# Four fused conditional residual layers as a hand-synchronised five-engine software pipeline over eight groups of four batches

A Trainium2 kernel in raw Bass, reviewed for correctness before it was run.

## The reference

~~~python
import numpy as np
import jax
import jax.numpy as jnp
def _softmax(x, axis=-1):
    return jax.nn.softmax(x, axis=axis)
def _gelu(x):
    return jax.nn.gelu(x, approximate=True)
def _silu(x):
    return jax.nn.silu(x)
def _sigmoid(x):
    return jax.nn.sigmoid(x)
def _layernorm(x, axis=-1, eps=1e-05):
    m = jnp.mean(x, axis=axis, keepdims=True)
    v = jnp.var(x, axis=axis, keepdims=True)
    return (x - m) / jnp.sqrt(v + eps)
def _scatter_add(tgt, idx, src, axis=0):
    return tgt.at[idx].add(src)
def _segment_sum(src, seg, n):
    return jax.ops.segment_sum(src, seg, n)
kernel_name = 'mk_cond_resid_d4_seqx_r8_7d1d31'
def setup_inputs(seed: int=0):
    np.random.seed(seed)
    _w = jnp.asarray
    def _rec_inputs():
        import jax
        import jax.numpy as jnp
        _rk = jax.random.key(seed)
        x = -0.0003929 + 0.9999 * jax.random.normal(jax.random.fold_in(_rk, 1), (32, 128, 128), jnp.float32)
        _lenS = 128 - jax.random.randint(jax.random.fold_in(_rk, 7), (32,), 0, max(1, 128 // 4) + 1, jnp.int32)
        _lenS2 = 128 - jax.random.randint(jax.random.fold_in(_rk, 8), (32,), 0, max(1, 128 // 4) + 1, jnp.int32)
        itok_B_0_7 = jax.random.randint(jax.random.fold_in(_rk, 11), (32,), 0, 8, jnp.int32)
        itok_B_0_2 = jax.random.randint(jax.random.fold_in(_rk, 12), (32,), 0, 3, jnp.int32)
        itok_B_0_6 = jax.random.randint(jax.random.fold_in(_rk, 13), (32,), 0, 7, jnp.int32)
        fside_BxSxS_0 = 4.13588e-05 + 0.999923 * jax.random.normal(jax.random.fold_in(_rk, 14), (32, 128, 128), jnp.float32)
        itok_B_0_5 = jax.random.randint(jax.random.fold_in(_rk, 15), (32,), 0, 6, jnp.int32)
        return (x, itok_B_0_7, itok_B_0_2, itok_B_0_6, fside_BxSxS_0, itok_B_0_5)
    x, itok_B_0_7, itok_B_0_2, itok_B_0_6, fside_BxSxS_0, itok_B_0_5 = _rec_inputs()
    def _L0_cond_setup():
        import jax, jax.numpy as jnp
        import numpy as np
        S, O, H = (8, 128, 128)
        B, N = (32, 64)
        key = jax.random.key(seed)
        k1, k2, k3, k4 = jax.random.split(key, 4)
        x = jax.random.normal(k1, (B, N, H), dtype=jnp.float32)
        subject_id = jax.random.randint(k2, (B,), 0, S)
        wbound = jnp.sqrt(2.0 / 6.0) * jnp.sqrt(3.0 / H)
        weight = jax.random.uniform(k3, (S, O, H), minval=-wbound, maxval=wbound, dtype=jnp.float32)
        bbound = 1.0 / jnp.sqrt(H)
        bias = jax.random.uniform(k4, (S, O), minval=-bbound, maxval=bbound, dtype=jnp.float32)
        return {'x': x, 'subject_id': subject_id, 'weight': weight, 'bias': bias}
    _L0_cond_all = _L0_cond_setup()
    _L0_cond_in = {k: v for k, v in _L0_cond_all.items() if k in ('weight', 'bias')}
    del _L0_cond_all
    def _L1_cond_setup():
        import jax, jax.numpy as jnp
        import numpy as np
        B, S, D, F, E = (8, 256, 128, 512, 5)
        def _dense(x, wi_, wo_):
            return jax.nn.relu(x @ wi_) @ wo_
        key = jax.random.key(seed)
        ks = jax.random.split(key, 9)
        sc = 0.02
        return {'hidden_states': jax.random.normal(ks[0], (B, S, D), jnp.float32), 'type_label': jax.random.randint(ks[1], (B,), 0, E, jnp.int32), 'wi': jax.random.normal(ks[2], (E, D, F), jnp.float32) * sc, 'wo': jax.random.normal(ks[3], (E, F, D), jnp.float32) * sc, 'swi': jax.random.normal(ks[4], (2, D, F), jnp.float32) * sc, 'swo': jax.random.normal(ks[5], (2, F, D), jnp.float32) * sc, 'g1': jax.random.normal(ks[6], (3 * D, D), jnp.float32) * sc, 'g2': jax.random.normal(ks[7], (D, 3), jnp.float32) * sc}
    _L1_cond_all = _L1_cond_setup()
    _L1_cond_in = {k: v for k, v in _L1_cond_all.items() if k in ('wi', 'wo', 'swi', 'swo', 'g1', 'g2')}
    del _L1_cond_all
    def _L2_cond_setup():
        import jax, jax.numpy as jnp
        import numpy as np
        N_PROFILES = 8
        HIDDEN = 128
        BOTTLENECK = 128
        EPS = 1e-05
        key = jax.random.key(seed)
        ks = jax.random.split(key, 8)
        B, S, H, K, P = (16, 256, HIDDEN, BOTTLENECK, N_PROFILES)
        down_w = jax.random.normal(ks[0], (P, H, K), dtype=jnp.float32) * (1.0 / np.sqrt(H))
        down_b = jax.random.normal(ks[1], (P, K), dtype=jnp.float32) * 0.01
        up_w = jax.random.normal(ks[2], (P, K, H), dtype=jnp.float32) * (1.0 / np.sqrt(K))
        up_b = jax.random.normal(ks[3], (P, H), dtype=jnp.float32) * 0.01
        ln_g = jnp.ones((P, H), dtype=jnp.float32)
        ln_b = jnp.zeros((P, H), dtype=jnp.float32)
        hidden = jax.random.normal(ks[4], (B, S, H), dtype=jnp.float32)
        profile_ids = jax.random.randint(ks[5], (B,), 0, P)
        return {'hidden': hidden, 'profile_ids': profile_ids, 'down_w': down_w, 'down_b': down_b, 'up_w': up_w, 'up_b': up_b, 'ln_g': ln_g, 'ln_b': ln_b}
    _L2_cond_all = _L2_cond_setup()
    _L2_cond_in = {k: v for k, v in _L2_cond_all.items() if k in ('down_w', 'down_b', 'up_w', 'up_b', 'ln_g', 'ln_b')}
    del _L2_cond_all
    def _L3_cond_setup():
        import jax, jax.numpy as jnp
        import numpy as np
        B, S, D = (8, 128, 128)
        NUM_STAGES = 6
        key = jax.random.key(seed)
        k1, k2, k3, k4, k5 = jax.random.split(key, 5)
        return {'query': jax.random.normal(k1, (B, S, D), dtype=jnp.float32), 'key': jax.random.normal(k2, (B, S, D), dtype=jnp.float32), 'value': jax.random.normal(k3, (B, S, D), dtype=jnp.float32), 'braak_embed': jax.random.normal(k4, (NUM_STAGES, D), dtype=jnp.float32), 'braak_stages': jax.random.randint(k5, (B,), 0, NUM_STAGES, dtype=jnp.int64)}
    _L3_cond_all = _L3_cond_setup()
    _L3_cond_in = {k: v for k, v in _L3_cond_all.items() if k in ('braak_embed',)}
    del _L3_cond_all
    return {'x': x, 'itok_B_0_7': itok_B_0_7, 'itok_B_0_2': itok_B_0_2, 'itok_B_0_6': itok_B_0_6, 'fside_BxSxS_0': fside_BxSxS_0, 'itok_B_0_5': itok_B_0_5, 'L0_cond_weight': _L0_cond_in['weight'], 'L0_cond_bias': _L0_cond_in['bias'], 'L1_cond_wi': _L1_cond_in['wi'], 'L1_cond_wo': _L1_cond_in['wo'], 'L1_cond_swi': _L1_cond_in['swi'], 'L1_cond_swo': _L1_cond_in['swo'], 'L1_cond_g1': _L1_cond_in['g1'], 'L1_cond_g2': _L1_cond_in['g2'], 'L2_cond_down_w': _L2_cond_in['down_w'], 'L2_cond_down_b': _L2_cond_in['down_b'], 'L2_cond_up_w': _L2_cond_in['up_w'], 'L2_cond_up_b': _L2_cond_in['up_b'], 'L2_cond_ln_g': _L2_cond_in['ln_g'], 'L2_cond_ln_b': _L2_cond_in['ln_b'], 'L3_cond_braak_embed': _L3_cond_in['braak_embed']}
def reference(x, itok_B_0_7, itok_B_0_2, itok_B_0_6, fside_BxSxS_0, itok_B_0_5, L0_cond_weight, L0_cond_bias, L1_cond_wi, L1_cond_wo, L1_cond_swi, L1_cond_swo, L1_cond_g1, L1_cond_g2, L2_cond_down_w, L2_cond_down_b, L2_cond_up_w, L2_cond_up_b, L2_cond_ln_g, L2_cond_ln_b, L3_cond_braak_embed):
    import jax
    import jax.numpy as jnp
    def _L0_cond_ref(x, subject_id, weight, bias):
        import jax, jax.numpy as jnp
        import numpy as np
        S, O, H = (8, 128, 128)
        B, N = (32, 64)
        W = weight[subject_id]
        b = bias[subject_id]
        y = jnp.einsum('bnh,boh->bno', x, W) + b[:, None, :]
        return y
    def _L1_cond_ref(hidden_states, type_label, wi, wo, swi, swo, g1, g2):
        import jax, jax.numpy as jnp
        import numpy as np
        B, S, D, F, E = (8, 256, 128, 512, 5)
        def _dense(x, wi_, wo_):
            return jax.nn.relu(x @ wi_) @ wo_
        x = hidden_states
        s0 = _dense(x, swi[0], swo[0])
        s1 = _dense(x, swi[1], swo[1])
        wi_sel = wi[type_label]
        wo_sel = wo[type_label]
        h = jax.nn.relu(jnp.einsum('bsd,bdf->bsf', x, wi_sel))
        eo = jnp.einsum('bsf,bfd->bsd', h, wo_sel)
        gate_in = jnp.concatenate([eo[:, 0], s0[:, 0], s1[:, 0]], axis=-1)
        w = jax.nn.softmax(jax.nn.relu(gate_in @ g1) @ g2, axis=-1)
        w = w[:, :, None, None]
        return eo * w[:, 0] + s0 * w[:, 1] + s1 * w[:, 2]
    def _L2_cond_ref(hidden, profile_ids, down_w, down_b, up_w, up_b, ln_g, ln_b):
        import jax, jax.numpy as jnp
        import numpy as np
        N_PROFILES = 8
        HIDDEN = 128
        BOTTLENECK = 128
        EPS = 1e-05
        Wd = down_w[profile_ids]
        bd = down_b[profile_ids][:, None]
        Wu = up_w[profile_ids]
        bu = up_b[profile_ids][:, None]
        g = ln_g[profile_ids][:, None]
        b = ln_b[profile_ids][:, None]
        z = jax.nn.relu(jnp.einsum('bsh,bhk->bsk', hidden, Wd) + bd)
        y = hidden + jnp.einsum('bsk,bkh->bsh', z, Wu) + bu
        mu = jnp.mean(y, axis=-1, keepdims=True)
        var = jnp.mean(jnp.square(y - mu), axis=-1, keepdims=True)
        return (y - mu) * jax.lax.rsqrt(var + EPS) * g + b
    def _L3_cond_ref(query, key, value, braak_embed, braak_stages):
        import jax, jax.numpy as jnp
        import numpy as np
        B, S, D = (8, 128, 128)
        NUM_STAGES = 6
        bias = braak_embed[braak_stages][..., None]
        q = query + bias
        attn = jnp.einsum('bsd,btd->bst', q, key)
        attn = jax.nn.softmax(attn, axis=-1)
        return jnp.einsum('bst,btd->bsd', attn, value)
    x = x + _L0_cond_ref(x, itok_B_0_7, L0_cond_weight, L0_cond_bias)
    x = x + _L1_cond_ref(x, itok_B_0_2, L1_cond_wi, L1_cond_wo, L1_cond_swi, L1_cond_swo, L1_cond_g1, L1_cond_g2)
    x = x + _L2_cond_ref(x, itok_B_0_6, L2_cond_down_w, L2_cond_down_b, L2_cond_up_w, L2_cond_up_b, L2_cond_ln_g, L2_cond_ln_b)
    x = x + _L3_cond_ref(x, fside_BxSxS_0, fside_BxSxS_0, L3_cond_braak_embed, itok_B_0_5)
    return x
_drawn_inputs = setup_inputs
def setup_inputs(seed=0):
    import zlib
    import numpy as np
    out = dict(_drawn_inputs(seed))
    spreads = {'L2_cond_ln_g': (1.0, 0.2), 'L2_cond_ln_b': (0.0, 0.1)}
    factors = {'L1_cond_g1': 8.0, 'L1_cond_g2': 8.0, 'L2_cond_down_b': 8.0, 'L2_cond_up_b': 8.0}
    for name, (base, spread) in spreads.items():
        noise = np.random.default_rng([zlib.crc32(name.encode()), seed]).standard_normal(out[name].shape)
        drawn = base * np.exp(spread * noise) if base else spread * noise
        out[name] = jnp.asarray(drawn.astype(out[name].dtype))
    for name, factor in factors.items():
        out[name] = (out[name] * factor).astype(out[name].dtype)
    return out
~~~

## The kernel

A first version; none has passed the check yet.

The kernel runs all four conditional residual layers on chip. It handles 32 batches as eight groups of four, and each slot overlaps the prep of group i+1, the MLP of group i, the gating and adapter of group i-1, and the attention of group i-2. Large MLP products are split into float32r high and low parts, so three fast matmuls recover close to fp32 accuracy. Per-batch weights are selected by DMA with loaded indices, and biases become per-partition columns through a one-hot matmul. Semaphores alone order the five engines, with slots 2 to 7 in a hardware loop.

~~~python
from contextlib import ExitStack
import concourse.bass as bass
from concourse import mybir
F32 = mybir.dt.float32
F32R = mybir.dt.float32r
I32 = mybir.dt.int32
ALU = mybir.AluOpType
ACT = mybir.ActivationFunctionType
AX = mybir.AxisListType
GB = 4
UNITS = 12
NSH = 8
EPS = 1e-5
RSQRT_MAGIC = float(0x5F3759DF)
NEWTON = 3
LN_STEPS = 3 + 3 * NEWTON
WRAP_FIRST, WRAP_LAST = 2, 7
def after(eng, sem, count):
    if isinstance(count, int) and count <= 0:
        return
    eng.wait_ge(sem, count)
class Slot:
    def __init__(self, i, p, h, prep, mlp, prev, attn):
        self.i, self.p, self.h = i, p, h
        self.prep = prep
        self.mlp = mlp
        self.prev = prev
        self.attn = attn
def run_slots(eng, body, before_slot=None):
    for i, flags in ((-1, (1, 0, 0, 0)), (0, (1, 1, 0, 0)), (1, (1, 1, 1, 0))):
        if before_slot:
            before_slot(i)
        body(Slot(i, i % 2, i // 2, *flags))
    with eng.Fori(WRAP_FIRST // 2, (WRAP_LAST + 1) // 2) as pair:
        for p in range(2):
            body(Slot(pair * 2 + p, p, pair, 1, 1, 1, 1))
    body(Slot(8, 0, 4, 0, 0, 1, 1))
    body(Slot(9, 1, 4, 0, 0, 0, 1))
def build(nc, x, id7, id2, id6, side, id5, w0, b0, wi, wo, swi, swo, g1, g2,
          down_w, down_b, up_w, up_b, ln_g, ln_b, embed, out):
    B, N, D = x.shape
    E, _, F = wi.shape
    P0, P2, P3 = w0.shape[0], down_w.shape[0], embed.shape[0]
    FC = F // D
    W = GB * N
    NG = B // GB
    RAW = F + FC * D
    assert N == D == 128 and W == 512 and FC == 4 and NG == 8
    with ExitStack() as ctx:
        def sb(name, shape, dt=F32):
            return ctx.enter_context(nc.sbuf_tensor(name, shape, dt))
        def sem(name):
            return ctx.enter_context(nc.semaphore(name))
        shared = sb("shared", [128, 2, 2, RAW], F32R)
        experts = sb("experts", [128, E, 2, RAW], F32R)
        w0_table = sb("w0_table", [128, P0, 128])
        ln_table = sb("ln_table", [128, 3, P2, 128])
        columns = sb("columns", [128, 3, B])
        g1_sb = sb("g1_sb", [128, 3, 128])
        g2_sb = sb("g2_sb", [128, 3])
        ident = sb("ident", [128, 128])
        ones = sb("ones", [128, 128])
        ids = sb("ids", [1, 4, B], I32)
        stage = sb("stage", [128, 2, RAW])
        w0_raw = sb("w0_raw", [128, P0, 128])
        ids_rows = sb("ids_rows", [P0, 3, B], I32)
        row_i = sb("row_i", [P0, 1], I32)
        row_f = sb("row_f", [P0, 1])
        onehot = sb("onehot", [P0, 3, B])
        bias_rows = sb("bias_rows", [P0, 3, 128])
        esel = sb("esel", [128, GB, 2, RAW], F32R)
        w0_sel = sb("w0_sel", [128, GB, 128])
        wd_sel = sb("wd_sel", [128, GB, 128])
        wu_sel = sb("wu_sel", [128, GB, 128])
        b0_sel = sb("b0_sel", [128, GB])
        bd_sel = sb("bd_sel", [128, GB])
        em_sel = sb("em_sel", [128, GB])
        xin = sb("xin", [128, 2, GB, 128])
        keys = sb("keys", [128, 2, GB, 128])
        xT = sb("xT", [128, W])
        x1T = sb("x1T", [128, 2, W])
        x1h = sb("x1h", [128, 2, W], F32R)
        x1l = sb("x1l", [128, 2, W], F32R)
        hid_hi = sb("hid_hi", [128, 4, W], F32R)
        hid_lo = sb("hid_lo", [128, 4, W], F32R)
        acc_sb = sb("acc_sb", [128, 2, 3, W])
        gprod = sb("gprod", [128, GB, 3])
        gmax = sb("gmax", [128, GB])
        gsub = sb("gsub", [128, GB, 3])
        gexp = sb("gexp", [128, GB, 3])
        gsum = sb("gsum", [128, GB])
        grec = sb("grec", [128, GB])
        gate = sb("gate", [128, GB, 3])
        x2T = sb("x2T", [128, W])
        x2n = sb("x2n", [128, W])
        x2b = sb("x2b", [128, W])
        zT = sb("zT", [128, W])
        y = sb("y", [128, W])
        stats = sb("stats", [128, GB, 6])
        meanvar = sb("meanvar", [128, GB, 2])
        var = sb("var", [128, GB])
        half = sb("half", [128, GB], I32)
        rstd = sb("rstd", [128, GB])
        nt = sb("nt", [128, 2, GB])
        yn = sb("yn", [128, W])
        yg = sb("yg", [128, W])
        x3 = sb("x3", [128, W])
        qT = sb("qT", [128, W])
        kT = sb("kT", [128, W])
        negmax = sb("negmax", [128, GB])
        probs = sb("probs", [128, W])
        psums = sb("psums", [128, GB])
        prec = sb("prec", [128, GB])
        pT = sb("pT", [128, W])
        o_sb = sb("o_sb", [128, W])
        hid_ps = [ctx.enter_context(nc.psum_tensor(f"hid_ps{n}", [128, W], F32)) for n in range(3)]
        acc_ps = [ctx.enter_context(nc.psum_tensor(f"acc_ps{n}", [128, W], F32)) for n in range(3)]
        misc = [ctx.enter_context(nc.psum_tensor(f"misc{n}", [128, W], F32)) for n in range(2)]
        ids_in = sem("ids_in")
        idrows_in = sem("idrows_in")
        w0_in = sem("w0_in")
        gates_in = sem("gates_in")
        lntab_in = sem("lntab_in")
        stage_in = [sem("stage_in0"), sem("stage_in1")]
        consts = sem("consts")
        w0t_done = sem("w0t_done")
        w0tab_ready = sem("w0tab_ready")
        rowf_ready = sem("rowf_ready")
        onehot_ready = sem("onehot_ready")
        cols_done = sem("cols_done")
        cols_ready = sem("cols_ready")
        tab_hi = sem("tab_hi")
        tab_lo = sem("tab_lo")
        x_in = [sem("x_in0"), sem("x_in1")]
        k_in = [sem("k_in0"), sem("k_in1")]
        w0_sel_in = sem("w0_sel_in")
        l2w_in = sem("l2w_in")
        esel_in = [sem(f"esel_in{b}") for b in range(GB)]
        stored = sem("stored")
        hid_done = sem("hid_done")
        out_done = sem("out_done")
        kt_done, xt_done, g1_done, x3t_done = sem("kt_done"), sem("xt_done"), sem("g1_done"), sem("x3t_done")
        g2_done, qk_done, l0_done, pt_done = sem("g2_done"), sem("qk_done"), sem("l0_done"), sem("pt_done")
        x2n_done, z_done, pv_done, y_done = sem("x2n_done"), sem("z_done"), sem("pv_done"), sem("y_done")
        hi_ready = sem("hi_ready")
        acc_ready = sem("acc_ready")
        kt_ready, xt_ready, qt_ready = sem("kt_ready"), sem("xt_ready"), sem("qt_ready")
        gexp_ready, probs_ready, x1h_ready = sem("gexp_ready"), sem("probs_ready"), sem("x1h_ready")
        pt_ready, x2n_ready, zt_ready = sem("pt_ready"), sem("x2n_ready"), sem("zt_ready")
        lo_ready = sem("lo_ready")
        gprod_ready, gmax_ready, gsub_ready = sem("gprod_ready"), sem("gmax_ready"), sem("gsub_ready")
        gate_steps, mixed = sem("gate_steps"), sem("mixed")
        negmax_ready, x1_ready, prec_ready = sem("negmax_ready"), sem("x1_ready"), sem("prec_ready")
        o_ready, y_ready = sem("o_ready"), sem("y_ready")
        stats_ready, meanvar_ready = sem("stats_ready"), sem("meanvar_ready")
        ln_steps, yn_ready = sem("ln_steps"), sem("yn_ready")
        b0_sel_ready, bd_sel_ready, em_sel_ready = sem("b0_sel_ready"), sem("bd_sel_ready"), sem("em_sel_ready")
        yg_steps, x3_ready = sem("yg_steps"), sem("x3_ready")
        x1l_ready, x2b_ready = sem("x1l_ready"), sem("x2b_ready")
        block = ctx.enter_context(nc.Block())
        def cols(t, b):
            return t[:, b * 128:(b + 1) * 128]
        TABLES = [(shared[:, e], swi[e], swo[e]) for e in range(2)] + \
                 [(experts[:, e], wi[e], wo[e]) for e in range(E)]
        @block.sync
        def _(sp):
            for n, t in enumerate((id7, id2, id6, id5)):
                sp.dma_start(ids[0:1, n, :], t.rearrange("(a b) -> a b", a=1)).then_inc(ids_in, 16)
            sp.dma_start(w0_raw[:, :, :], w0.rearrange("s o h -> o s h")).then_inc(w0_in, 16)
            def load_x(g, p):
                first = (g * GB) % B
                sp.dma_start(xin[:, p], x[bass.ds(first, GB)].rearrange("b n d -> n b d")).then_inc(x_in[p], 16)
            def load_w0(g):
                for b in range(GB):
                    who = sp.value_load(ids[0:1, 0, bass.ds((g * GB + b) % B, 1)], min_val=0, max_val=P0 - 1)
                    sp.dma_start(w0_sel[:, b, :], w0_table[:, bass.ds(who, 1), :]).then_inc(w0_sel_in, 16)
            def load_stage(n):
                if n >= 2:
                    sp.wait_ge(tab_lo, n - 1)
                sp.dma_start(stage[:, n % 2, 0:F], TABLES[n][1]).then_inc(stage_in[n % 2], 16)
                sp.dma_start(stage[:, n % 2, F:RAW].rearrange("p (c d) -> p c d", c=FC),
                             TABLES[n][2].rearrange("(c p) d -> p c d", p=128)).then_inc(stage_in[n % 2], 16)
            load_x(0, 0)
            for n, (t, rows) in enumerate(((id7, P0), (id6, P2), (id5, P3))):
                sp.dma_start(ids_rows[0:rows, n, :], t.partition_broadcast(rows)).then_inc(idrows_in, 16)
            for n, (t, rows) in enumerate(((b0, P0), (down_b, P2), (embed, P3))):
                sp.dma_start(bias_rows[0:rows, n, :], t).then_inc(idrows_in, 16)
            load_stage(0)
            load_stage(1)
            sp.wait_ge(ids_in, 64)
            sp.wait_ge(w0tab_ready, 2)
            load_w0(0)
            for n, t in enumerate((up_b, ln_g, ln_b)):
                sp.dma_start(ln_table[:, n], t.partition_broadcast(128)).then_inc(lntab_in, 16)
            sp.dma_start(g1_sb[:, :, :], g1.rearrange("(c p) j -> p c j", p=128)).then_inc(gates_in, 16)
            sp.dma_start(g2_sb[:, :], g2).then_inc(gates_in, 16)
            for n in range(2, 2 + E):
                load_stage(n)
            def slot(s):
                i, p, h = s.i, s.p, s.h
                if s.prev:
                    after(sp, y_done, i - 1)
                    for b in range(GB):
                        who = sp.value_load(ids[0:1, 2, bass.ds(i * GB - GB + b, 1)], min_val=0, max_val=P2 - 1)
                        sp.dma_start(wd_sel[:, b, :], down_w[bass.ds(who, 1)].rearrange("s h k -> (s h) k")).then_inc(l2w_in, 16)
                        sp.dma_start(wu_sel[:, b, :], up_w[bass.ds(who, 1)].rearrange("s k h -> (s k) h")).then_inc(l2w_in, 16)
                if s.mlp:
                    for b in range(GB):
                        after(sp, out_done, i * UNITS - GB + b + 1)
                        who = sp.value_load(ids[0:1, 1, bass.ds(i * GB + b, 1)], min_val=0, max_val=E - 1)
                        sp.dma_start(esel[:, b].rearrange("p t f -> p (t f)").bitcast(F32),
                                     experts[:, bass.ds(who, 1)].rearrange("p e t f -> p (e t f)").bitcast(F32)).then_inc(esel_in[b], 16)
                if s.prev:
                    after(sp, pv_done, i - 2)
                    sp.dma_start(keys[:, 1 - p], side[bass.ds(i * GB - GB, GB)].rearrange("b n d -> n b d")).then_inc(k_in[1 - p], 16)
                if s.prep:
                    after(sp, xt_done, i + 1)
                    load_x(i + 2, p)
                    after(sp, l0_done, i + 2)
                    load_w0(i + 2)
                if s.attn:
                    after(sp, o_ready, i - 1)
                    sp.dma_start(out[bass.ds(i * GB - 2 * GB, GB)].rearrange("b n d -> n b d"),
                                 o_sb[:, :].rearrange("n (b d) -> n b d", b=GB)).then_inc(stored, 16)
            def tables_first(i):
                if i == 0:
                    sp.wait_ge(tab_lo, 2 + E)
            run_slots(sp, slot, tables_first)
            sp.wait_ge(x_in[0], 16 * (NG // 2 + 1))
            sp.wait_ge(x_in[1], 16 * (NG // 2 + 1))
            sp.wait_ge(w0_sel_in, 16 * GB * (NG + 2))
            sp.wait_ge(stored, 16 * NG)
        @block.tensor
        def _(pe):
            def transposes(bank, src, done):
                for b in range(GB):
                    mm = pe.transpose(cols(bank, b), src(b), ident[:, :])
                mm.then_inc(done, 1)
            pe.wait_ge(consts, 3)
            pe.wait_ge(w0_in, 16)
            for half_ in range(2):
                transposes(misc[half_], lambda b: w0_raw[:, half_ * GB + b, :], w0t_done)
            pe.wait_ge(idrows_in, 96)
            pe.wait_ge(onehot_ready, 1)
            for n, rows in enumerate((P0, P2, P3)):
                mm = pe.matmul(hid_ps[0][:, n * B:(n + 1) * B], bias_rows[0:rows, n, :], onehot[0:rows, n, :],
                               start=True, stop=True)
            mm.then_inc(cols_done, 1)
            pe.wait_ge(w0tab_ready, 2)
            def hidden(k, s):
                i, p = s.i, s.p
                bank = hid_ps[k % 3]
                if k == 0:
                    pe.wait_ge(x1h_ready, i + 1)
                    pe.wait_ge(x1l_ready, i + 1)
                    if isinstance(i, int) and i == 0:
                        pe.wait_ge(cols_ready, 1)
                after(pe, lo_ready, i * UNITS + k - 2)
                if k < NSH:
                    e, c = k // FC, k % FC
                    if isinstance(i, int) and i == 0 and c == 0:
                        pe.wait_ge(tab_lo, e + 1)
                    w_hi, w_lo = cols(shared[:, e, 0], c), cols(shared[:, e, 1], c)
                    pe.matmul(bank[:, :], w_hi, x1h[:, p], start=True, stop=False)
                    pe.matmul(bank[:, :], w_lo, x1h[:, p], start=False, stop=False)
                    mm = pe.matmul(bank[:, :], w_hi, x1l[:, p], start=False, stop=True)
                else:
                    b = k - NSH
                    pe.wait_ge(esel_in[b], i * 16 + 16)
                    xh, xl = cols(x1h[:, p], b), cols(x1l[:, p], b)
                    for c in range(FC):
                        w_hi, w_lo = cols(esel[:, b, 0], c), cols(esel[:, b, 1], c)
                        pe.matmul(cols(bank, c), w_hi, xh, start=True, stop=False)
                        pe.matmul(cols(bank, c), w_lo, xh, start=False, stop=False)
                        mm = pe.matmul(cols(bank, c), w_hi, xl, start=False, stop=True)
                mm.then_inc(hid_done, 1)
            def output(k, i):
                pe.wait_ge(lo_ready, i * UNITS + k + 1)
                h_hi, h_lo = hid_hi[:, k % 4], hid_lo[:, k % 4]
                if k < NSH:
                    e, c = k // FC, k % FC
                    if c == 0:
                        after(pe, acc_ready, i * 3 - 2 + e)
                    w_hi, w_lo = cols(shared[:, e, 0], FC + c), cols(shared[:, e, 1], FC + c)
                    pe.matmul(acc_ps[e][:, :], w_hi, h_hi, start=(c == 0), stop=False)
                    pe.matmul(acc_ps[e][:, :], w_lo, h_hi, start=False, stop=False)
                    mm = pe.matmul(acc_ps[e][:, :], w_hi, h_lo, start=False, stop=(c == FC - 1))
                else:
                    b = k - NSH
                    if b == 0:
                        after(pe, acc_ready, i * 3)
                    o = cols(acc_ps[2], b)
                    for c in range(FC):
                        w_hi, w_lo = cols(esel[:, b, 0], FC + c), cols(esel[:, b, 1], FC + c)
                        pe.matmul(o, w_hi, cols(h_hi, c), start=(c == 0), stop=False)
                        pe.matmul(o, w_lo, cols(h_hi, c), start=False, stop=False)
                        mm = pe.matmul(o, w_hi, cols(h_lo, c), start=False, stop=(c == FC - 1))
                mm.then_inc(out_done, 1)
            def piece(t, s):
                i, p, h = s.i, s.p, s.h
                bank = misc[t % 2]
                if t == 0 and s.attn:
                    pe.wait_ge(k_in[p], h * 16)
                    after(pe, o_ready, i - 2)
                    transposes(bank, lambda b: keys[:, p, b, :], kt_done)
                if t == 1 and s.prep:
                    pe.wait_ge(x_in[1 - p], (h + 1 + p) * 16)
                    after(pe, y_ready, i - 1)
                    transposes(bank, lambda b: xin[:, 1 - p, b, :], xt_done)
                if t == 2 and s.prev:
                    if isinstance(i, int) and i == 1:
                        pe.wait_ge(gates_in, 32)
                    pe.wait_ge(acc_ready, i * 3)
                    after(pe, kt_ready, i - 2 + 1)
                    for n, a in enumerate((2, 0, 1)):
                        tok0 = acc_sb[:, 1 - p, a].rearrange("d (b n) -> d b n", b=GB)[:, :, 0]
                        mm = pe.matmul(bank[:, 0:GB], g1_sb[:, n, :], tok0, start=(n == 0), stop=(n == 2))
                    mm.then_inc(g1_done, 1)
                if t == 3 and s.attn:
                    pe.wait_ge(x3_ready, i - 1)
                    after(pe, xt_ready, i + 2) if s.prep else None
                    transposes(bank, lambda b: cols(x3, b), x3t_done)
                if t == 4 and s.prev:
                    pe.wait_ge(gprod_ready, i)
                    mm = pe.matmul(bank[:, 0:GB * 3], ones[:, :], gprod[:, :, :].rearrange("j b k -> j (b k)"),
                                   start=True, stop=True)
                    mm.then_inc(g2_done, 1)
                if t == 5 and s.attn:
                    pe.wait_ge(qt_ready, i - 1)
                    pe.wait_ge(kt_ready, i - 1)
                    for b in range(GB):
                        mm = pe.matmul(cols(bank, b), cols(qT, b), cols(kT, b), start=True, stop=True)
                    mm.then_inc(qk_done, 1)
                if t == 6 and s.prep:
                    pe.wait_ge(xt_ready, i + 2)
                    pe.wait_ge(w0_sel_in, (i + 2) * (16 * GB))
                    if s.prev:
                        pe.wait_ge(gsub_ready, i)
                    for b in range(GB):
                        mm = pe.matmul(cols(bank, b), w0_sel[:, b, :], cols(xT, b), start=True, stop=True)
                    mm.then_inc(l0_done, 1)
                if t == 7 and s.attn:
                    pe.wait_ge(probs_ready, i - 1)
                    transposes(bank, lambda b: cols(probs, b), pt_done)
                if t == 8 and s.prev:
                    pe.wait_ge(mixed, i * 3)
                    if s.prep:
                        pe.wait_ge(x1_ready, i + 2)
                    transposes(bank, lambda b: cols(x2T, b), x2n_done)
                if t == 9 and s.prev:
                    pe.wait_ge(l2w_in, i * (32 * GB))
                    if s.attn:
                        pe.wait_ge(pt_ready, i - 1)
                    for b in range(GB):
                        mm = pe.matmul(cols(bank, b), wd_sel[:, b, :], cols(x2T, b), start=True, stop=True)
                    mm.then_inc(z_done, 1)
                if t == 10 and s.attn:
                    pe.wait_ge(pt_ready, i - 1)
                    if s.prev:
                        pe.wait_ge(x2n_ready, i)
                    for b in range(GB):
                        mm = pe.matmul(cols(bank, b), cols(pT, b), keys[:, p, b, :], start=True, stop=True)
                    mm.then_inc(pv_done, 1)
                if t == 11 and s.prev:
                    pe.wait_ge(zt_ready, i)
                    for b in range(GB):
                        mm = pe.matmul(cols(bank, b), cols(zT, b), wu_sel[:, b, :], start=True, stop=True)
                    mm.then_inc(y_done, 1)
            def slot(s):
                for t in range(UNITS):
                    if s.mlp:
                        hidden(t, s)
                    if t >= 2 and s.mlp:
                        output(t - 2, s.i)
                    if t < 2 and s.prev:
                        output(t + UNITS - 2, s.i - 1)
                    piece(t, s)
            run_slots(pe, slot)
        @block.scalar
        def _(act):
            for half_ in range(2):
                act.wait_ge(w0t_done, half_ + 1)
                act.activation(w0_table[:, half_ * GB:(half_ + 1) * GB, :].rearrange("p s o -> p (s o)"),
                               misc[half_][:, :], ACT.Copy).then_inc(w0tab_ready, 1)
            def table_hi(n):
                act.wait_ge(stage_in[n % 2], 32 * (n // 2 + 1))
                act.activation(TABLES[n][0][:, 0], stage[:, n % 2], ACT.Copy).then_inc(tab_hi, 1)
            def setup(i):
                if i == -1:
                    table_hi(0)
                    table_hi(1)
                if i == 0:
                    for n in range(2, 2 + E):
                        table_hi(n)
            def slot(s):
                i, p = s.i, s.p
                def relu_hi(k):
                    act.wait_ge(hid_done, i * UNITS + k + 1)
                    after(act, out_done, i * UNITS + k - 3)
                    act.activation(hid_hi[:, k % 4], hid_ps[k % 3][:, :], ACT.Relu).then_inc(hi_ready, 1)
                def acc_out(a, g, q):
                    act.wait_ge(out_done, g * UNITS + (FC, 2 * FC, UNITS)[a])
                    if a == 0:
                        after(act, mixed, g * 3 - 3)
                    act.activation(acc_sb[:, q, a], acc_ps[a][:, :], ACT.Copy).then_inc(acc_ready, 1)
                for t in range(UNITS):
                    if s.mlp:
                        relu_hi(t)
                    if t == 0 and s.attn:
                        act.wait_ge(kt_done, i - 1)
                        after(act, qk_done, i - 2)
                        act.activation(kT[:, :], misc[0][:, :], ACT.Copy).then_inc(kt_ready, 1)
                    if t == 1 and s.prev:
                        acc_out(2, i - 1, 1 - p)
                    if t == 1 and s.prep:
                        act.wait_ge(xt_done, i + 2)
                        after(act, x1_ready, i + 1)
                        act.activation(xT[:, :], misc[1][:, :], ACT.Copy).then_inc(xt_ready, 1)
                    if t == 3 and s.attn:
                        act.wait_ge(x3t_done, i - 1)
                        act.wait_ge(em_sel_ready, i - 1)
                        for b in range(GB):
                            op = act.activation(cols(qT, b), cols(misc[1], b), ACT.Identity, bias=em_sel[:, b:b + 1])
                        op.then_inc(qt_ready, 1)
                    if t == 5 and s.prev:
                        act.wait_ge(gsub_ready, i)
                        act.activation(gexp[:, :, :], gsub[:, :, :], ACT.Exp).then_inc(gexp_ready, 1)
                    if t == 5 and s.mlp:
                        acc_out(0, i, p)
                    if t == 6 and s.attn:
                        act.wait_ge(negmax_ready, i - 1)
                        for b in range(GB):
                            op = act.activation(cols(probs, b), cols(misc[1], b), ACT.Exp, bias=negmax[:, b:b + 1],
                                                accum_out=psums[:, b:b + 1])
                        op.then_inc(probs_ready, 1)
                    if t == 7 and s.prep:
                        act.wait_ge(x1_ready, i + 2)
                        act.activation(x1h[:, 1 - p], x1T[:, 1 - p], ACT.Copy).then_inc(x1h_ready, 1)
                    if t == 7 and s.attn:
                        act.wait_ge(pt_done, i - 1)
                        act.activation(pT[:, :], misc[1][:, :], ACT.Copy).then_inc(pt_ready, 1)
                    if t == 8 and s.prev:
                        act.wait_ge(x2n_done, i)
                        after(act, x3_ready, i - 1)
                        act.activation(x2n[:, :], misc[0][:, :], ACT.Copy).then_inc(x2n_ready, 1)
                    if t == 9 and s.mlp:
                        acc_out(1, i, p)
                    if t == 9 and s.prev:
                        act.wait_ge(z_done, i)
                        act.wait_ge(bd_sel_ready, i)
                        after(act, y_done, i - 1)
                        for b in range(GB):
                            op = act.activation(cols(zT, b), cols(misc[1], b), ACT.Relu, bias=bd_sel[:, b:b + 1])
                        op.then_inc(zt_ready, 1)
            run_slots(act, slot, setup)
        @block.vector
        def _(dve):
            dve.wait_ge(consts, 4)
            dve.tensor_copy(row_f[:, :], row_i[:, :]).then_inc(rowf_ready, 1)
            dve.wait_ge(rowf_ready, 1)
            dve.wait_ge(idrows_in, 96)
            for n, rows in enumerate((P0, P2, P3)):
                op = dve.tensor_scalar(onehot[0:rows, n, :], ids_rows[0:rows, n, :], row_f[0:rows, :], None, ALU.is_equal)
            op.then_inc(onehot_ready, 1)
            dve.wait_ge(cols_done, 1)
            dve.tensor_copy(columns[:, :, :].rearrange("p n b -> p (n b)"), hid_ps[0][:, 0:3 * B]).then_inc(cols_ready, 1)
            def table_lo(n):
                dve.wait_ge(tab_hi, n + 1)
                dve.tensor_tensor(TABLES[n][0][:, 1], stage[:, n % 2], TABLES[n][0][:, 0].bitcast(F32),
                                  ALU.subtract).then_inc(tab_lo, 1)
            def setup(i):
                if i == -1:
                    table_lo(0)
                    table_lo(1)
                if i == 0:
                    for n in range(2, 2 + E):
                        table_lo(n)
            def per_batch(a):
                return a.unsqueeze(2).broadcast_to([128, GB, 3])
            def ln_rstd(g):
                n = [0]
                def chained(op):
                    op.then_inc(ln_steps, 1)
                    n[0] += 1
                    dve.wait_ge(ln_steps, g * LN_STEPS + n[0])
                dve.wait_ge(meanvar_ready, g + 1)
                chained(dve.tensor_scalar(var[:, :], meanvar[:, :, 1], EPS, None, ALU.add))
                chained(dve.tensor_scalar(half[:, :], var[:, :].bitcast(I32), 1, None, ALU.arith_shift_right))
                chained(dve.tensor_scalar(rstd[:, :].bitcast(I32), half[:, :], -1.0, RSQRT_MAGIC, ALU.mult, ALU.add))
                for _ in range(NEWTON):
                    chained(dve.tensor_tensor(nt[:, 0], rstd[:, :], rstd[:, :], ALU.mult))
                    chained(dve.scalar_tensor_tensor(out=nt[:, 1], in0=nt[:, 0], scalar=-0.5, in1=var[:, :],
                                                     op0=ALU.mult, op1=ALU.mult))
                    chained(dve.scalar_tensor_tensor(out=rstd[:, :], in0=nt[:, 1], scalar=1.5, in1=rstd[:, :],
                                                     op0=ALU.add, op1=ALU.mult))
            def slot(s):
                i, p = s.i, s.p
                def relu_lo(k):
                    dve.wait_ge(hi_ready, i * UNITS + k + 1)
                    dve.scalar_tensor_tensor(out=hid_lo[:, k % 4], in0=hid_ps[k % 3][:, :], scalar=0.0,
                                             in1=hid_hi[:, k % 4].bitcast(F32), op0=ALU.max, op1=ALU.subtract).then_inc(lo_ready, 1)
                def mix(n):
                    src = x1T[:, 1 - p] if n == 0 else x2T[:, :]
                    for b in range(GB):
                        op = dve.scalar_tensor_tensor(out=cols(x2T, b), in0=cols(acc_sb[:, 1 - p, (2, 0, 1)[n]], b),
                                                      scalar=gate[:, b, n:n + 1], in1=cols(src, b), op0=ALU.mult, op1=ALU.add)
                    op.then_inc(mixed, 1)
                for t in range(UNITS):
                    if s.mlp:
                        relu_lo(t)
                    if t == 0 and s.attn:
                        for b in range(GB):
                            if b == 0:
                                dve.wait_ge(stats_ready, i - 1)
                            op = dve.bn_aggr(meanvar[:, b, :], stats[:, b, :])
                        op.then_inc(meanvar_ready, 1)
                        ln_rstd(i - 2)
                    if t == 1 and s.attn:
                        after(dve, x3_ready, i - 2)
                        for b in range(GB):
                            op = dve.tensor_scalar(cols(yn, b), cols(y, b), meanvar[:, b, 0:1], rstd[:, b:b + 1],
                                                   ALU.subtract, ALU.mult)
                        op.then_inc(yn_ready, 1)
                    if t == 2 and s.prev:
                        dve.wait_ge(g1_done, i)
                        after(dve, g2_done, i - 1)
                        dve.scalar_tensor_tensor(out=gprod[:, :, :], in0=per_batch(misc[0][:, 0:GB]), scalar=0.0,
                                                 in1=g2_sb[:, :].unsqueeze(1).broadcast_to([128, GB, 3]),
                                                 op0=ALU.max, op1=ALU.mult).then_inc(gprod_ready, 1)
                    if t == 4 and s.prev:
                        dve.wait_ge(g2_done, i)
                        logits = misc[0][:, 0:GB * 3].rearrange("p (b k) -> p b k", b=GB)
                        dve.tensor_reduce(gmax[:, :], logits, AX.X, ALU.max).then_inc(gmax_ready, 1)
                        dve.wait_ge(gmax_ready, i)
                        dve.tensor_tensor(gsub[:, :, :], logits, per_batch(gmax[:, :]), ALU.subtract).then_inc(gsub_ready, 1)
                    if t == 5 and s.attn:
                        dve.wait_ge(qk_done, i - 1)
                        dve.tensor_reduce(negmax[:, :], misc[1][:, :].rearrange("p (b n) -> p b n", b=GB), AX.X, ALU.max,
                                          negate=True).then_inc(negmax_ready, 1)
                    if t == 5 and s.prev:
                        dve.wait_ge(gexp_ready, i)
                        dve.tensor_reduce(gsum[:, :], gexp[:, :, :], AX.X, ALU.add).then_inc(gate_steps, 1)
                        dve.wait_ge(gate_steps, i * 3 - 2)
                        dve.reciprocal(grec[:, :], gsum[:, :]).then_inc(gate_steps, 1)
                        dve.wait_ge(gate_steps, i * 3 - 1)
                        dve.tensor_tensor(gate[:, :, :], gexp[:, :, :], per_batch(grec[:, :]), ALU.mult).then_inc(gate_steps, 1)
                        dve.wait_ge(gate_steps, i * 3)
                        dve.wait_ge(acc_ready, i * 3)
                        after(dve, z_done, i - 1)
                        mix(0)
                    if t == 6 and s.prep:
                        dve.wait_ge(l0_done, i + 2)
                        dve.wait_ge(b0_sel_ready, i + 2)
                        for b in range(GB):
                            op = dve.scalar_tensor_tensor(out=cols(x1T[:, 1 - p], b), in0=cols(misc[0], b),
                                                          scalar=b0_sel[:, b:b + 1], in1=cols(xT, b), op0=ALU.add, op1=ALU.add)
                        op.then_inc(x1_ready, 1)
                    if t == 6 and s.prev:
                        dve.wait_ge(mixed, i * 3 - 2)
                        mix(1)
                    if t == 7 and s.prev:
                        dve.wait_ge(mixed, i * 3 - 1)
                        mix(2)
                    if t == 7 and s.attn:
                        dve.wait_ge(probs_ready, i - 1)
                        dve.reciprocal(prec[:, :], psums[:, :]).then_inc(prec_ready, 1)
                    if t == 10 and s.attn:
                        dve.wait_ge(pv_done, i - 1)
                        dve.wait_ge(prec_ready, i - 1)
                        after(dve, stored, i * 16 - 32)
                        for b in range(GB):
                            op = dve.scalar_tensor_tensor(out=cols(o_sb, b), in0=cols(misc[0], b), scalar=prec[:, b:b + 1],
                                                          in1=cols(x3, b), op0=ALU.mult, op1=ALU.add)
                        op.then_inc(o_ready, 1)
                    if t == 11 and s.prev:
                        dve.wait_ge(y_done, i)
                        dve.wait_ge(x2b_ready, i)
                        dve.tensor_tensor(y[:, :], misc[1][:, :], x2b[:, :], ALU.add).then_inc(y_ready, 1)
                        dve.wait_ge(y_ready, i)
                        for b in range(GB):
                            op = dve.bn_stats(stats[:, b, :], cols(y, b))
                        op.then_inc(stats_ready, 1)
            run_slots(dve, slot, setup)
        @block.gpsimd
        def _(pool):
            pool.memset(ones[:, :], 1.0).then_inc(consts, 1)
            pool.memset(ident[:, :], 0.0).then_inc(consts, 1)
            pool.wait_ge(consts, 2)
            pool.affine_select(out=ident[:, :], in_=ident[:, :], compare_op=ALU.not_equal, fill=1.0,
                               base=0, pattern=[[-1, 128]], channel_multiplier=1).then_inc(consts, 1)
            pool.iota(row_i[:, :], [[0, 1]], base=0, channel_multiplier=1).then_inc(consts, 1)
            pool.wait_ge(cols_ready, 1)
            pool.wait_ge(ids_in, 64)
            pool.wait_ge(lntab_in, 48)
            def ln_row(n, g, b):
                who = pool.value_load(ids[0:1, 2, bass.ds(g * GB + b, 1)], min_val=0, max_val=P2 - 1)
                return [ln_table[:, m, bass.ds(who, 1), :].rearrange("p s d -> p (s d)") for m in n]
            def slot(s):
                i, p = s.i, s.p
                if s.attn:
                    after(pool, qt_ready, i - 2)
                    pool.tensor_copy(em_sel[:, :], columns[:, 2, bass.ds(i * GB - 2 * GB, GB)]).then_inc(em_sel_ready, 1)
                if s.prep:
                    after(pool, x1_ready, i + 1)
                    pool.tensor_copy(b0_sel[:, :], columns[:, 0, bass.ds((i * GB + GB) % B, GB)]).then_inc(b0_sel_ready, 1)
                if s.prev:
                    after(pool, zt_ready, i - 1)
                    pool.tensor_copy(bd_sel[:, :], columns[:, 1, bass.ds(i * GB - GB, GB)]).then_inc(bd_sel_ready, 1)
                if s.attn:
                    pool.wait_ge(yn_ready, i - 1)
                    after(pool, o_ready, i - 2)
                    rows = [ln_row((1, 2), i - 2, b) for b in range(GB)]
                    for b in range(GB):
                        op = pool.tensor_tensor(cols(yg, b), cols(yn, b), rows[b][0], ALU.mult)
                    op.then_inc(yg_steps, 1)
                    pool.wait_ge(yg_steps, i * 2 - 3)
                    for b in range(GB):
                        op = pool.tensor_tensor(cols(yg, b), cols(yg, b), rows[b][1], ALU.add)
                    op.then_inc(yg_steps, 1)
                    pool.wait_ge(yg_steps, i * 2 - 2)
                    pool.tensor_tensor(x3[:, :], yg[:, :], x2n[:, :], ALU.add).then_inc(x3_ready, 1)
                if s.prep:
                    pool.wait_ge(x1h_ready, i + 2)
                    pool.tensor_tensor(x1l[:, 1 - p], x1T[:, 1 - p], x1h[:, 1 - p].bitcast(F32),
                                       ALU.subtract).then_inc(x1l_ready, 1)
                if s.prev:
                    pool.wait_ge(x2n_ready, i)
                    after(pool, y_ready, i - 1)
                    rows = [ln_row((0,), i - 1, b) for b in range(GB)]
                    for b in range(GB):
                        op = pool.tensor_tensor(cols(x2b, b), cols(x2n, b), rows[b][0], ALU.add)
                    op.then_inc(x2b_ready, 1)
            run_slots(pool, slot)
_INS = ["x", "itok_B_0_7", "itok_B_0_2", "itok_B_0_6", "fside_BxSxS_0", "itok_B_0_5",
        "L0_cond_weight", "L0_cond_bias", "L1_cond_wi", "L1_cond_wo", "L1_cond_swi", "L1_cond_swo",
        "L1_cond_g1", "L1_cond_g2", "L2_cond_down_w", "L2_cond_down_b", "L2_cond_up_w", "L2_cond_up_b",
        "L2_cond_ln_g", "L2_cond_ln_b", "L3_cond_braak_embed"]
def kernel(**inputs):
    import numpy as _np
    import concourse.bacc as _bacc
    from concourse import mybir as _mybir
    from concourse.bass_utils import run_bass_kernel_spmd as _run
    nc = _bacc.Bacc("TRN2", target_bir_lowering=False, num_devices=1)
    arrays, args = {}, []
    for name in _INS:
        a = _np.ascontiguousarray(inputs[name])
        arrays[f"in_{name}_dram"] = a
        args.append(nc.dram_tensor(f"in_{name}_dram", a.shape, _mybir.dt.from_np(a.dtype), kind="ExternalInput").ap())
    shape = inputs["x"].shape
    args.append(nc.dram_tensor("out_0_dram", shape, _mybir.dt.float32, kind="ExternalOutput").ap())
    build(nc, *args)
    r = _run(nc, [arrays], core_ids=[0])
    return r.results[0]["out_0_dram"]
~~~

## The check

The check is the build for the chip, then a run in the instruction-level simulator with its race detector on. The run must end, and the outputs must be finite and agree with the reference within bounds. The ways it can end:

A. it passes
B. a data race: two accesses to the same memory (SBUF, PSUM or DRAM) that nothing orders, a PSUM bank conflict among them
C. a semaphore race: a wait that different increments can meet, or an increment or clear that is not ordered with a wait and can change what the wait sees
D. deadlock or hang: instructions wait on each other for ever, whether the build finds the cycle, the simulator stops, or the run times out
E. NaN or inf turns up in an output or on the way
F. wrong values: finite, but they differ from the reference by more than the check allows
G. a read of memory that was never written or still holds another tile's data, or an access out of bounds
H. the build refuses the kernel: no space, an operand or instruction that the hardware rules do not allow, or a check of the builder such as low-precision accumulation
I. the chip stops the program with an error

## The review, before the run

**Space.** The SBUF tensors add up to about 209,400 bytes per partition, against about 212,990 usable. PSUM uses 3+3+2 = 8 banks. Both fit, SBUF narrowly.

**Hidden banks and hid_hi/hid_lo.** For unit u = 12i+k, `after(pe, lo_ready, i * UNITS + k - 2)` frees bank u%3 after unit u-3 was read. `after(act, out_done, i * UNITS + k - 3)` frees slot u%4 after output u-4. Both are exact.

**acc_ps and acc_sb.** The copy of accumulator a for group g brings `acc_ready` to 3g+a+1. The waits `i * 3 - 2 + e` and `i * 3` match that. Reuse of acc_sb waits for `mixed` at 3(g-1), which is correct. Interleaved start flags never hit an open group: each shared accumulator owns a bank, and each expert group closes before the next starts.

**misc banks.** Even pieces chain through kt, gprod, gsub, x1, x2n and o. Odd pieces chain through xt, qt, probs, pt, zt and y. The edge slots (-1, 0, 1, 8, 9) were checked separately. For example, slot 8 piece 3 follows the slot 7 read of `y` through `yn_ready` and `x3_ready`.

**DMA counts.**
- `x_in` gets five loads per parity, and `(h + 1 + p) * 16` gives 16, 16, 32, 32 from slot -1 on.
- `k_in` reaches 64 by slots 8 and 9.
- `w0_sel_in` ends at 640 and `l2w_in` grows by 128 per slot.
- `esel` for expert b waits `out_done` at 12i-3+b, the exact release.
- No two loads that share a semaphore overlap with a partial wait between them.

**Deadlock.** Every wait in slot i is met by an earlier slot or in the same slot, for PE, ACT and DVE in an earlier or the same unit. Stage loads 4 to 6 depend on ACT and DVE `setup(0)`. Those need only slot -1, whose inputs SP has already issued.

**Same-engine hazards.** DVE read-after-write is guarded throughout (`gate_steps`, `ln_steps`, `y_ready`). The x1T write at t=6 follows mix(0)'s read with only engine order between them. That is an in-order write after read, so a small risk.

**Builder risk.** The float32r tables reach `esel` through an F32 bitcast DMA. `w0_sel[:, b, :]` is loaded from a `[128, 1, 128]` source. Either could be refused.

**Layouts of layers 0 to 2.** The transposed w0, the gate order (2, 0, 1), the adapter products, bn_stats and the magic-number rsqrt with three Newton steps all match the reference. The group 8 prep in slot 7 is harmless wrapped work.

**Layer 3, least trusted.** The reference forms `braak_embed[braak_stages][..., None]`, of shape (32, 128, 1), and adds it to a query of shape (32, 128, 128). The 128 axis of the bias therefore lines up with the token axis: q[b,s,d] = x3[b,s,d] + e[b,s].

In the kernel, x3 has tokens on partitions. Piece 3 transposes it, so misc[1] holds features on partitions and tokens along the free axis. `em_sel` comes from `columns[:, 2, ...]`, one embedding entry per partition. The line `act.activation(cols(qT, b), cols(misc[1], b), ACT.Identity, bias=em_sel[:, b:b + 1])` therefore adds e[b,d], indexed by feature. S and D are both 128, so no shape check can notice.

The size of the effect follows from the scores. The reference adds e[s]·Σ_d k[t,d] to the score of (s,t). The kernel adds Σ_d e[d]·k[t,d], the same for every s. With unit-normal embedding and keys, each term has a spread near √128 ≈ 11 over t. The softmax is unscaled and sharp, so many rows will select other keys, and the attention output changes by order one. Nothing later compensates, because `em_sel` has no other use. Max-subtraction keeps everything finite.

The synchronisation looks sound, so the run should finish and then fail on values.

Chances: A 3%, B 6%, C 2%, D 3%, E 1%, F 74%, G 2%, H 8%, I 1%.

Forecast: F

## The result

The version failed with a data race.

~~~text
RaceCondition: Single-core race (core 0)
WRITE(x1T) without proper synchronization with prior op READ(x1T) which is DVE instruction #45, but this WRITE is only synchronized with DVE instructions through #44.
Prior Instruction I-2861 : DVE TensorScalarPtr wait:S[acc_ready]>=3 out=[dt.float32@x2T_set:[[512, 128], [1, 128]]] in=[dt.float32@acc_sb_set+1024:[[3072, 128], [1, 128]], dt.float32@gate_set:[[12, 128], [1, 1]], dt.float32@x1T_set:[[1024, 128], [1, 128]]] op0=AluOpType.mult reverse0=False op1=AluOpType.add reverse1=False apply_transpose=False is_tensor_scalar_addr=False is_scalar_tensor_tensor=True is_tensor_tensor_scan=False negate_second_output=False 
Current Instruction I-2869 : DVE TensorScalarPtr wait:S[b0_sel_ready]>=3 out=[dt.float32@x1T_set:[[1024, 128], [1, 128]]] in=[dt.float32@misc0_set:[[512, 128], [1, 128]], dt.float32@b0_sel_set:[[4, 128], [1, 1]], dt.float32@xT_set:[[512, 128], [1, 128]]] op0=AluOpType.add reverse0=False op1=AluOpType.add reverse1=False apply_transpose=False is_tensor_scalar_addr=False is_scalar_tensor_tensor=True is_tensor_tensor_scan=False negate_second_output=False 
~~~

## The repair

A later version passed the same check. Against the failing version:

~~~diff
--- before.py
+++ after.py
@@ -105,6 +105,7 @@
         yn = sb("yn", [128, W])
         yg = sb("yg", [128, W])
         x3 = sb("x3", [128, W])
+        xq = sb("xq", [128, W])
         qT = sb("qT", [128, W])
         kT = sb("kT", [128, W])
         negmax = sb("negmax", [128, GB])
@@ -155,7 +156,7 @@
         stats_ready, meanvar_ready = sem("stats_ready"), sem("meanvar_ready")
         ln_steps, yn_ready = sem("ln_steps"), sem("yn_ready")
         b0_sel_ready, bd_sel_ready, em_sel_ready = sem("b0_sel_ready"), sem("bd_sel_ready"), sem("em_sel_ready")
-        yg_steps, x3_ready = sem("yg_steps"), sem("x3_ready")
+        yg_steps, x3_ready, xq_ready = sem("yg_steps"), sem("x3_ready"), sem("xq_ready")
         x1l_ready, x2b_ready = sem("x1l_ready"), sem("x2b_ready")
         block = ctx.enter_context(nc.Block())
         def cols(t, b):
@@ -317,9 +318,9 @@
                         mm = pe.matmul(bank[:, 0:GB], g1_sb[:, n, :], tok0, start=(n == 0), stop=(n == 2))
                     mm.then_inc(g1_done, 1)
                 if t == 3 and s.attn:
-                    pe.wait_ge(x3_ready, i - 1)
+                    pe.wait_ge(xq_ready, i - 1)
                     after(pe, xt_ready, i + 2) if s.prep else None
-                    transposes(bank, lambda b: cols(x3, b), x3t_done)
+                    transposes(bank, lambda b: cols(xq, b), x3t_done)
                 if t == 4 and s.prev:
                     pe.wait_ge(gprod_ready, i)
                     mm = pe.matmul(bank[:, 0:GB * 3], ones[:, :], gprod[:, :, :].rearrange("j b k -> j (b k)"),
@@ -418,10 +419,7 @@
                         act.activation(xT[:, :], misc[1][:, :], ACT.Copy).then_inc(xt_ready, 1)
                     if t == 3 and s.attn:
                         act.wait_ge(x3t_done, i - 1)
-                        act.wait_ge(em_sel_ready, i - 1)
-                        for b in range(GB):
-                            op = act.activation(cols(qT, b), cols(misc[1], b), ACT.Identity, bias=em_sel[:, b:b + 1])
-                        op.then_inc(qt_ready, 1)
+                        act.activation(qT[:, :], misc[1][:, :], ACT.Copy).then_inc(qt_ready, 1)
                     if t == 5 and s.prev:
                         act.wait_ge(gsub_ready, i)
                         act.activation(gexp[:, :, :], gsub[:, :, :], ACT.Exp).then_inc(gexp_ready, 1)
@@ -429,6 +427,7 @@
                         acc_out(0, i, p)
                     if t == 6 and s.attn:
                         act.wait_ge(negmax_ready, i - 1)
+                        after(act, prec_ready, i - 2)
                         for b in range(GB):
                             op = act.activation(cols(probs, b), cols(misc[1], b), ACT.Exp, bias=negmax[:, b:b + 1],
                                                 accum_out=psums[:, b:b + 1])
@@ -505,13 +504,13 @@
                         op = dve.scalar_tensor_tensor(out=cols(x2T, b), in0=cols(acc_sb[:, 1 - p, (2, 0, 1)[n]], b),
                                                       scalar=gate[:, b, n:n + 1], in1=cols(src, b), op0=ALU.mult, op1=ALU.add)
                     op.then_inc(mixed, 1)
+                if s.attn:
+                    dve.wait_ge(stats_ready, i - 1)
                 for t in range(UNITS):
                     if s.mlp:
                         relu_lo(t)
                     if t == 0 and s.attn:
                         for b in range(GB):
-                            if b == 0:
-                                dve.wait_ge(stats_ready, i - 1)
                             op = dve.bn_aggr(meanvar[:, b, :], stats[:, b, :])
                         op.then_inc(meanvar_ready, 1)
                         ln_rstd(i - 2)
@@ -549,6 +548,8 @@
                         after(dve, z_done, i - 1)
                         mix(0)
                     if t == 6 and s.prep:
+                        if s.prev:
+                            dve.wait_ge(mixed, i * 3 - 2)
                         dve.wait_ge(l0_done, i + 2)
                         dve.wait_ge(b0_sel_ready, i + 2)
                         for b in range(GB):
@@ -575,8 +576,10 @@
                     if t == 11 and s.prev:
                         dve.wait_ge(y_done, i)
                         dve.wait_ge(x2b_ready, i)
+                        after(dve, yn_ready, i - 1)
                         dve.tensor_tensor(y[:, :], misc[1][:, :], x2b[:, :], ALU.add).then_inc(y_ready, 1)
                         dve.wait_ge(y_ready, i)
+                        after(dve, meanvar_ready, i - 1)
                         for b in range(GB):
                             op = dve.bn_stats(stats[:, b, :], cols(y, b))
                         op.then_inc(stats_ready, 1)
@@ -598,7 +601,7 @@
             def slot(s):
                 i, p = s.i, s.p
                 if s.attn:
-                    after(pool, qt_ready, i - 2)
+                    after(pool, xq_ready, i - 2)
                     pool.tensor_copy(em_sel[:, :], columns[:, 2, bass.ds(i * GB - 2 * GB, GB)]).then_inc(em_sel_ready, 1)
                 if s.prep:
                     after(pool, x1_ready, i + 1)
@@ -607,9 +610,9 @@
                     after(pool, zt_ready, i - 1)
                     pool.tensor_copy(bd_sel[:, :], columns[:, 1, bass.ds(i * GB - GB, GB)]).then_inc(bd_sel_ready, 1)
                 if s.attn:
+                    rows = [ln_row((1, 2), i - 2, b) for b in range(GB)]
                     pool.wait_ge(yn_ready, i - 1)
                     after(pool, o_ready, i - 2)
-                    rows = [ln_row((1, 2), i - 2, b) for b in range(GB)]
                     for b in range(GB):
                         op = pool.tensor_tensor(cols(yg, b), cols(yn, b), rows[b][0], ALU.mult)
                     op.then_inc(yg_steps, 1)
@@ -619,14 +622,19 @@
                     op.then_inc(yg_steps, 1)
                     pool.wait_ge(yg_steps, i * 2 - 2)
                     pool.tensor_tensor(x3[:, :], yg[:, :], x2n[:, :], ALU.add).then_inc(x3_ready, 1)
+                    pool.wait_ge(x3_ready, i - 1)
+                    pool.wait_ge(em_sel_ready, i - 1)
+                    after(pool, x3t_done, i - 2)
+                    pool.tensor_tensor(xq[:, :].rearrange("n (b d) -> n b d", b=GB), x3[:, :].rearrange("n (b d) -> n b d", b=GB),
+                                       em_sel[:, :].unsqueeze(2).broadcast_to([128, GB, 128]), ALU.add).then_inc(xq_ready, 1)
                 if s.prep:
                     pool.wait_ge(x1h_ready, i + 2)
                     pool.tensor_tensor(x1l[:, 1 - p], x1T[:, 1 - p], x1h[:, 1 - p].bitcast(F32),
                                        ALU.subtract).then_inc(x1l_ready, 1)
                 if s.prev:
+                    rows = [ln_row((0,), i - 1, b) for b in range(GB)]
                     pool.wait_ge(x2n_ready, i)
                     after(pool, y_ready, i - 1)
-                    rows = [ln_row((0,), i - 1, b) for b in range(GB)]
                     for b in range(GB):
                         op = pool.tensor_tensor(cols(x2b, b), cols(x2n, b), rows[b][0], ALU.add)
                     op.then_inc(x2b_ready, 1)
~~~

## Which parts matter

Each of these was run through the same check:

- the repair without its part at lines 578 to 601 (from `dve.tensor_tensor(y[:, :], misc[1][:, :], x2b[:, :], ALU.add).then_inc`) of the failing version: passed the check
- only the part of the repair at lines 513 to 552 (from `if b == 0:`) of the failing version: failed with a data race ("RaceCondition: Single-core race (core 0) / READ(stats) without proper synchronization with prior op WRITE(stats) which is DVE instruction #68, but this READ is only synchronized with DVE instructions through #67. / Prior Instruction I-2898 : DVE BNStats wait:S[y_ready]>=1 out=[dt.float32@stats_set:[[24, 128], [1, 6]]] in=[dt.float32@y_set:[[512, 128], [1, 128]]] ")
- the repair without its part at lines 320 to 424 (from `pe.wait_ge(x3_ready, i - 1)`) of the failing version: gave wrong values ("output 0 (32, 128, 128): relative error 4.064e-01 (under 2e-2 is asked for); farthest at (4, 20, 126): -7.758700847625732 for -0.725600004196167")
- the repair without its part at lines 432 to 508 (from `for b in range(GB):`) of the failing version: failed with a data race ("RaceCondition: Single-core race (core 0) / READ(stats) without proper synchronization with prior op WRITE(stats) which is DVE instruction #68, but this READ is only synchronized with DVE instructions through #67. / Prior Instruction I-2882 : DVE BNStats wait:S[y_ready]>=1 out=[dt.float32@stats_set:[[24, 128], [1, 6]]] in=[dt.float32@y_set:[[512, 128], [1, 128]]] ")
- the repair without its part at lines 610 to 629 (from `pool.wait_ge(yn_ready, i - 1)`) of the failing version: deadlocked ("DeadlockException: Deadlock detected! / simulate(): machine quiescent with 10 timeline(s) still parked — deadlock: /   core 0 I-1761: parked on SemWait { wait: SyncWait { sync_type: semaphore, id: 172, ant_name: Some("xq_ready"), wait_mode: sem_ge_reg, wait_value: None, wait_reg: Some("PE_tmp_1669") }, receive_overhead_ns: 12 }")
- only the part of the repair at lines 108 to 158 (from `qT = sb("qT", [128, W])`) of the failing version: failed with a data race, as before

## Why

The fault lies between two DVE blocks of one slot. At t == 5, `mix(0)` reads `x1T[:, 1 - p]` as its `src`. At t == 6, the prep block writes `cols(x1T[:, 1 - p], b)`, the same half, for group i+1. Between that read and that write DVE waits only on `hi_ready` (through `relu_lo`), `l0_done` and `b0_sel_ready`.

The operands place the trip. The first operation waits on `acc_ready` >= 3, which is i * 3 with i = 1. The second waits on `b0_sel_ready` >= 3, which is i + 2 with i = 1. So it is slot 1, with p = 1 and `x1T` half 0: group 0 is being read and group 2 written.

The DVE numbers can be counted out, with waits not counted:
- five operations before the slots;
- two `table_lo` and four x1 operations in slot -1, reaching #11;
- five `table_lo`, reaching #16;
- twelve `relu_lo` and four x1 operations in slot 0, reaching #32;
- in slot 1: three `relu_lo`, the gprod operation (#36), two `relu_lo`, gmax and gsub (#39, #40), `relu_lo(5)` (#41), gsum, `grec` and `gate` (#42 to #44).

`mix(0)` is therefore #45 to #48, and #45 is its b = 0 operation. After `gate`, DVE waits on `gate_steps` >= 3, so it has observed itself through #44. No later wait raises that. `l0_done` descends from `gsub_ready`, which is #40. `b0_sel_ready` descends from an earlier `x1_ready`. `hi_ready` for unit 6 brings no more than `gsub_ready`, which ACT waited for at t == 5, and older `lo_ready` counts.

`mix(0)` does signal, through `mixed`. The failing version even contains `dve.wait_ge(mixed, i * 3 - 2)`, but just after the x1 block, in front of `mix(1)`.

The cure is the added `if s.prev: dve.wait_ge(mixed, i * 3 - 2)` ahead of the x1 write. After `mix(0)` of slot i the count is 3(i-1)+1 = 3i-2, so the wait puts the write behind the completion of those reads. This is real ordering, not only silence. Slots without `prev` run no `mix`, so the condition is right.

The run with only lines 513 to 552 shows this: the x1T report is gone and the simulator goes on to a report on `stats`. The `xq` declarations alone leave the failure as before.

That `stats` report is a product of splitting the repair. Lines 513 to 552 delete `dve.wait_ge(stats_ready, i - 1)` from t == 0, and lines 432 to 508 put it back at the top of the slot. The two runs that have the deletion but not lines 432 to 508 have no such wait. By the same count #68 is the first `bn_stats` of slot 1. The failing version has the wait, so these runs show no second race in it.

The deadlock run is likewise an artefact. PE waits on `xq_ready` in piece 3, and the only increment is the Pool addition that was left out.

Lines 320 to 424, with the `xq` declarations and the Pool addition, have nothing to do with the race. They repair a second, real fault: the stage embedding was added per feature instead of per token. Without lines 320 to 424 the run ends with relative error 4.064e-01.

Lines 578 to 601 are not needed; the repair passes without them. `meanvar_ready` is already waited for in `ln_rstd`, and `x2b_ready` already follows the Pool's wait on `yn_ready`.

The smallest repair of the race is the one `mixed` wait. With the `xq` change it should pass; neither reduction was run. The runs do not settle whether `after(act, prec_ready, i - 2)`, the move of the `stats_ready` wait or the earlier `ln_row` loads matter. The code suggests not for the first: DVE waits on `prec_ready` at t == 10, before the next slot's `negmax`.

## On a chip

Harm from this race is not shown and seems unlikely: the Trainium skill ("VectorE: DVE Perf Modes") measures stale data for a dependent read straight after a write on VectorE and says that one intervening operation removes it, whereas here a read comes first and `relu_lo(6)` stands between it and the write. That page does not measure a write after a read between two instructions, and no chip run is shown.

## The review in hindsight

The review found the exact pair and dismissed it: "The x1T write at t=6 follows mix(0)'s read with only engine order between them. That is an in-order write after read, so a small risk." It rated a pair with issue order alone as a small risk, although the check runs a race detector, and gave B 6%.

The code offered a test before any run. Asking which of its own operations DVE had last observed as finished gives `gate_steps`, which covers everything up to `gate` and nothing of `mix(0)`. The needed wait, `dve.wait_ge(mixed, i * 3 - 2)`, stands one block too late. DVE also waits on its own semaphores elsewhere, as in `ln_rstd`, which should have made a bare same-engine pair stand out.

The layer 3 finding was right: the embedding did go on the wrong axis, and the run without lines 320 to 424 shows wrong values. It could not be the first failure, because the detector stops the run before outputs are compared.

The sentence "The synchronisation looks sound" conflicts with the pair the review had already named.

## What to carry to other kernels

In hand-synchronised code checked with a race detector, treat a write after a read between two compute instructions on the same engine as needing a wait or an explicit drain, just like a read after a write. For each buffer rewritten inside a pipeline slot, find the last of the engine's own operations it has waited for, and check that this covers every earlier reader on that engine; readers on other engines need a check of their own. A suitable wait that sits one block below the write does not help. When two faults are found, forecast the one that stops the run before the outputs are compared.
